# A change to a kernel

A Trainium2 kernel in raw Bass. Each change is traced through the code before it is run; then its result is given, and at the end why.

## The inputs

The reference program's inputs, by name, type and shape:

~~~text
x: float32 [4, 256, 256]
ctx_1024: float32 [4, 256, 128]
g_xattn: float32 [1]
g_ffn: float32 [1]
L0_xattn_Wq: float32 [128, 128]
L0_xattn_bq: float32 [128]
L0_xattn_Wk: float32 [128, 128]
L0_xattn_bk: float32 [128]
L0_ffn_gate_w: float32 [64, 256]
L0_ffn_mask_up_w: float32 [8, 256, 8]
L0_ffn_gate_proj_w: float32 [8, 176, 256]
L0_ffn_up_proj_w: float32 [8, 176, 256]
L0_ffn_down_proj_w: float32 [8, 256, 176]
L0_ffn_inv_map: int32 [8, 8]
~~~

## The kernel

This version passes the check below. Parts that the changes do not touch are left out, as marked.

~~~python
from contextlib import ExitStack
import numpy as np
import concourse.bass as bass
from concourse import mybir
ALU = mybir.AluOpType
ACT = mybir.ActivationFunctionType
AX = mybir.AxisListType
F32 = mybir.dt.float32
F16 = mybir.dt.float16
I32 = mybir.dt.int32
P = 128
B, L, D = 4, 256, 256
C = 128
E, G, GS, INNER = 64, 8, 8, 176
T = B * L // P
TB = L // P
KD = D // P
CH = 512
NCH = B * L // CH
TC = CH // P
BC = CH // L
GI = G * INNER
NJ = GI // P
SG = 5
# ... lines 25 to 31 stand in the diff
def mu_segments():
    out = []
# ... lines 34 to 40 left out
K_ID, K_NEG, K_IOTA, K_END = 0, P, P + 1, P + 2
def constants():
    c = np.zeros((P, K_END), np.float32)
    c[:, K_ID:K_ID + P] = np.eye(P)
# ... lines 45 to 56 stand in the diff
        def sem(name):
            return ctx.enter_context(nc.semaphore(name))
        ctx_sb = sb("ctx_sb", [P, B * L])
        wqk_sb, bqk_sb = sb("wqk_sb", [P, 2, C]), sb("bqk_sb", [P, 2])
        gates_sb, tg = sb("gates_sb", [P, 2]), sb("tg", [P, 2])
        cst = sb("cst", [P, K_END])
        x_sb = sb("x_sb", [P, T, D])
# ... lines 64 to 68 left out
        down_hl = sb("down_hl", [P, NJ, 2, D], F16)
# ... lines 70 to 74 left out
        mu_hi = sb("mu_hi", [P, 2, 2, INNER], F16)
        mu = sb("mu", [P, 2, GI], F16)
# ... lines 77 to 94 stand in the diff
        top8 = sb("top8", [P, T, 8])
        weT = sb("weT", [E, B * L])
        fexp, live = score, rest
# ... lines 98 to 135 stand in the diff
        s_wlo = [[sem(f"{name}{piece}_lo_ready") for piece in range(2)] for name in ("gate", "up")]
# ... lines 137 to 143 stand in the diff
        dve_step, pool_step = sem("dve_step"), sem("pool_step")
        SEG = mu_segments()
        DOWN_PIECES = [(n * NJ // 4, (n + 1) * NJ // 4) for n in range(4)]
        MU_BANK = (4, 5)
        WARM_UP = 34
        ident = cst[:, K_ID:K_ID + P]
        neg_mu = cst[:, K_NEG:K_NEG + 1]
        xv = x.rearrange("b (t p) d -> p (b t) d", p=P)
# ... lines 152 to 156 left out
        def _(sp):
            def weights(w, piece):
                name, src = (("gate", gateT), ("up", upT))[w]
# ... lines 160 to 179 stand in the diff
            sp.wait_ge(s_st, 16 * T)
        @block.tensor
        def _(pe):
            def split_mm(dst, lhi, llo, rhi, rlo, start, stop):
                pe.matmul(dst, lhi, rhi, start=start, stop=False)
                pe.matmul(dst, lhi, rlo, start=False, stop=False)
# ... lines 186 to 193 stand in the diff
                    i = pe.matmul(bank[ENERGY[b]][:, t * L:(t + 1) * L], qT[:, m:m + P], kT[:, b * L:(b + 1) * L],
                                  start=True, stop=True)
                i.then_inc(s_e, 1)
            def transpose_batch(b, src, dst_bank, done):
                for k in range(KD):
                    for t in range(TB):
# ... lines 200 to 222 stand in the diff
                pe.wait_ge(s_x2lo, BC * (ch + 1))
# ... lines 224 to 231 left out
            def we_transpose(ch):
                pe.wait_ge(s_we, ch + 1)
                for t in range(TC):
                    i = pe.transpose(bank[ROUTE_T][0:E, t * P:(t + 1) * P], we[:, ch * TC + t, :], ident)
                i.then_inc(s_weT, 1)
            def gather(ch):
# ... lines 238 to 244 left out
                i.then_inc(s_fl, 1)
            def stack_transpose(ch):
# ... lines 247 to 265 stand in the diff
                if n >= 2:
# ... lines 267 to 273 left out
            def tile_x(ch, w, c, par, used):
                if used is not None:
                    pe.wait_ge((s_silu, s_a)[w], used)
# ... lines 277 to 280 left out
            def tile_soft(ch, w, c, s, par):
# ... lines 282 to 295 stand in the diff
            pe.wait_ge(ld["wqk"], 16)
            pe.wait_ge(ld["ctx0"], 16)
            project(0)
            pe.wait_ge(s_kc, 1)
# ... lines 300 to 311 stand in the diff
            pe.wait_ge(s_kc, 2)
            pe.wait_ge(s_qc, 2)
            energy(2)
            energy(3)
# ... lines 316 to 367 stand in the diff
                        unit(1, 2 * i + h, s, (NJ + h) % 2, NJ + 2 * i + h - 1)
            unit(1, NJ - 1, 1, (2 * NJ - 1) % 2, 2 * NJ - 2)
            def down_tile(t, h, used):
# ... lines 371 to 382 stand in the diff
            pe.wait_ge(s_ahi, NJ)
            pe.wait_ge(s_alo, NJ)
# ... lines 385 to 389 left out
            pe.wait_ge(s_ahi, NCH * NJ)
            pe.wait_ge(s_alo, NCH * NJ)
# ... lines 392 to 395 left out
        def _(act):
            act.dma_start(ctx_sb[:, 0:CH], ctxT[:, 0:CH]).then_inc(ld["ctx0"], 16)
# ... lines 398 to 404 stand in the diff
                for t in range(b * TB, (b + 1) * TB):
                    act.activation(att[:, t, :], bank[ENERGY[b]][:, (t % TB) * L:(t % TB + 1) * L], ACT.Exp,
                                   bias=rmax[:, t:t + 1], accum_out=rsum[:, t:t + 1]).then_inc(s_exp, 1)
# ... lines 408 to 423 stand in the diff
                    n = ch * TC + t
                    act.activation(score[:, n, :], bank[ROUTE][:, t * E:(t + 1) * E], ACT.Exp,
                                   bias=lmax[:, n:n + 1], accum_out=lsum[:, n:n + 1]).then_inc(s_lexp, 1)
            def weT_copy(ch):
                act.wait_ge(s_weT, ch + 1)
                act.copy(weT[:, ch * CH:(ch + 1) * CH], bank[ROUTE_T][0:E, :]).then_inc(s_weTc, 1)
            def flat_exp(ch):
                act.wait_ge(s_fl, ch + 1)
                act.activation(fexp[:, ch * TC:(ch + 1) * TC, :].rearrange("p t e -> p (t e)"),
# ... lines 433 to 444 stand in the diff
                act.copy(w_hi[w][:, :, cols], w32[w][:, :, cols]).then_inc(s_whi[w], 1)
            def down_hi(n):
                c = slice(*DOWN_PIECES[n])
                act.copy(down_hl[:, c, 0, :], down32[:, c, :]).then_inc(s_dhi, 1)
            def mu_high(n):
# ... lines 450 to 452 left out
                    act.wait_ge(s_mu, n - 1)
# ... lines 454 to 524 stand in the diff
                    n = 2 * i + (NJ + h)
# ... lines 526 to 528 left out
        def _(pool):
            def clear(tile):
                return pool.memset(tile.bitcast(F32) if tile.dtype == F16 else tile, 0.0)
            def reciprocal_root(var, rstd, src, b, batches, ready, done):
                r = slice(b * TB, (b + batches) * TB)
                pool.wait_ge(ready, b + batches)
                step(pool.tensor_scalar(var[:, r], src[:, r, 1], EPS, None, ALU.add))
                pool.tensor_tensor(rstd[:, r], var[:, r], half[:, 0:batches * TB], ALU.pow).then_inc(done, batches)
            steps = [0]
            def step(instruction):
                steps[0] += 1
                instruction.then_inc(pool_step, 1)
                pool.wait_ge(pool_step, steps[0])
            def weight_lo(w, piece, k):
                pool.wait_ge(s_whi[w], piece + 1)
# ... lines 544 to 554 stand in the diff
                    pool.tensor_scalar(att[:, t, :], att[:, t, :], rinv[:, t:t + 1], tg[:, 0:1],
                                       ALU.mult, ALU.mult).then_inc(s_att[b // BC], 1)
            def activation_low(n, c, par, tok):
# ... lines 558 to 570 stand in the diff
            for pad, mask in ((pad_hi, mask_hi), (pad_lo, mask_lo)):
                for s, first in ((0, 0), (1, 1)):
                    for k in range(KD):
                        g0 = BASE[s] + first
                        dst = pad[:, k, s, :].rearrange("p (g w) -> p g w", w=P)[:, first:SG, 0:3 * COPY]
                        dst = dst.rearrange("p g (r c) -> p g r c", r=3)[:, :, :, 0:GS]
# ... lines 577 to 582 stand in the diff
            step(pool.tensor_tensor(inv_f[:, :], inv_f[:, :], inv_n[:, :], ALU.add))
            step(pool.tensor_scalar(inv_f[:, :], inv_f[:, :], 0.0, float(E - 1), ALU.max, ALU.min))
# ... lines 585 to 610 stand in the diff
                                       ALU.subtract).then_inc(s_dlo, 1)
# ... lines 612 to 617 left out
        def _(dve):
            steps = [0]
            def step(instruction):
                steps[0] += 1
                instruction.then_inc(dve_step, 1)
                dve.wait_ge(dve_step, steps[0])
# ... lines 624 to 630 left out
                i.then_inc(done, 1)
# ... lines 632 to 645 stand in the diff
                dve.tensor_reduce(rmax[:, b * TB:(b + 1) * TB],
                                  bank[ENERGY[b]][:, :].rearrange("p (t n) -> p t n", t=TB), AX.X, ALU.max,
                                  negate=True).then_inc(s_rmax, 1)
            def sum_reciprocal(b):
                dve.wait_ge(s_exp, (b + 1) * TB)
                dve.reciprocal(rinv[:, b * TB:(b + 1) * TB], rsum[:, b * TB:(b + 1) * TB]).then_inc(s_rinv, 1)
            def scale_att(b):
                sum_reciprocal(b)
                dve.wait_ge(s_rinv, b + 1)
                for t in range(b * TB, (b + 1) * TB):
# ... lines 656 to 665 stand in the diff
                for t in range(b * TB, (b + 1) * TB):
                    i = dve.tensor_scalar(xh2[:, t, :], x_sb[:, t, :], mv2[:, t, 0:1], rstd2[:, t:t + 1],
                                          ALU.subtract, ALU.mult)
                i.then_inc(s_xh2, 1)
# ... lines 670 to 676 stand in the diff
                dve.tensor_reduce(lmax[:, ch * TC:(ch + 1) * TC],
                                  bank[ROUTE][:, 0:TC * E].rearrange("p (t e) -> p t e", t=TC), AX.X, ALU.max,
                                  negate=True).then_inc(s_lmax, 1)
            def top_scores(ch):
                r, tiles = slice(ch * TC, (ch + 1) * TC), range(ch * TC, (ch + 1) * TC)
                dve.wait_ge(s_lexp, (ch + 1) * TC)
# ... lines 683 to 689 left out
                for t in tiles:
# ... lines 691 to 715 stand in the diff
                    i = dve.tensor_copy(stk[:, r, s, COPY:2 * COPY], src)
# ... lines 717 to 725 stand in the diff
                dve.tensor_tensor(w_lo[w][:, k, cols], w32[w][:, k, cols], w_hi[w][:, k, cols],
                                  ALU.subtract).then_inc(s_wlo[w][piece], 1)
            def mu_stack(n):
                s, slot, a, z = SEG[n]
                dve.wait_ge(s_muhi, n + 1)
                dve.scalar_tensor_tensor(mu[:, :, a:z], mu_hi[:, n % 2, :, 0:z - a], neg_mu,
# ... lines 732 to 810 stand in the diff
           L0_ffn_mask_up_w, L0_ffn_gate_proj_w, L0_ffn_up_proj_w, L0_ffn_down_proj_w, L0_ffn_inv_map):
    import concourse.bacc as bacc
    from concourse.bass_utils import run_bass_kernel_spmd
    inv = np.ascontiguousarray(L0_ffn_inv_map).reshape(-1)
    if inv.dtype.itemsize == 8:
        inv = inv.view(np.int32)[::2]
# ... lines 817 to 822 stand in the diff
        "gateT": np.asarray(L0_ffn_gate_proj_w).reshape(GI, D).T,
        "upT": np.asarray(L0_ffn_up_proj_w).reshape(GI, D).T,
        "downT": np.asarray(L0_ffn_down_proj_w).transpose(0, 2, 1).reshape(GI, D),
        "maskgwT": np.concatenate([np.asarray(L0_ffn_mask_up_w).transpose(1, 0, 2).reshape(D, E),
# ... lines 827 to 833 stand in the diff
    args = [nc.dram_tensor(k, v.shape, mybir.dt.from_np(v.dtype), kind="ExternalInput").ap()
# ... lines 835 to 839 left out
~~~

## The check

Each version is built for the chip and then run in the instruction-level simulator with its race detector on. The run must end, and the outputs must be finite and agree with the reference within bounds. A version can fail by a data race, a semaphore race, a deadlock, NaN or inf, wrong values, a read of memory that it has not written, or a refusal by the build. The simulator fills memory that was never written with NaN and refuses most reads of bytes that still belong to an earlier tile. The race detector takes semaphore waits and drains, with what follows from them, as order. Queue order serves between TensorE's matmuls and transposes, except in the row-tile case below; on another engine it does not order a compute instruction's write after an earlier compute instruction's read, whatever the distance. It also counts as data races, when nothing orders them, two engines on one PSUM bank and 32-partition quadrant, reads included; two matmuls from different row tiles of one tiling mode into one bank and quadrant; and two Pool instructions in which different Q7 cores both read or both write the same 16 partitions, the cores being counted from each operand's start partition. A wait on an engine's compute instruction covers its earlier compute instructions. Most reads of SBUF or PSUM bytes last written under another tensor's name are refused, padding included.

## Change 1, to the kernel above

~~~diff
--- before.py
+++ after.py
@@ -25,7 +25,6 @@
 COPY = SG * GS
 BASE = (0, G - SG)
 SPLIT = 6
-SC_SCALE = 256.0
 EPS = 1e-5
 TINY = 2.0 ** -40
 EDGE = SPLIT * P
@@ -45,12 +44,12 @@
     c[COPY:2 * COPY, K_NEG] = -1.0
     c[:, K_IOTA] = np.arange(P)
     return c
-def indicator():
-    c = np.zeros((2 * G, GI), np.float32)
-    for r in range(2 * G):
-        c[r, r % G * INNER:(r % G + 1) * INNER] = 1.0 / SC_SCALE
-    return c
-def block_kernel(nc, ctxT, x, wqkT, bqk, gates, gateT, upT, downT, maskgwT, inv_map, consts, ind, out):
+def scalar_pieces(c):
+    first, edge = c * P // INNER, (c * P // INNER + 1) * INNER - c * P
+    if edge < P:
+        return (first, 0, edge), (first + 1, edge, P)
+    return (first, 0, P // 2), (first, P // 2, P)
+def block_kernel(nc, ctxT, x, xT, wqkT, bqk, gates, gateT, upT, downT, maskgwT, inv_map, consts, out):
     with ExitStack() as ctx:
         def sb(name, shape, dt=F32):
             return ctx.enter_context(nc.sbuf_tensor(name, shape, dt))
@@ -77,18 +76,17 @@
         inv_i, inv_f, inv_n = sb("inv_i", [E, E], I32), sb("inv_f", [E, E]), sb("inv_n", [E, E])
         onehot = sb("onehot", [E, E])
         id16 = sb("id16", [P, P], F16)
-        ind32, ind16 = sb("ind32", [2 * G, GI]), sb("ind16", [P, GI], F16)
         qT, kT = sb("qT", [P, B * L]), sb("kT", [P, B * L])
-        xh1 = sb("xh1", [P, T, D])
         stats, mv = sb("stats", [P, TC, 6]), sb("mv", [P, T, 2])
         stats2, mv2 = sb("stats2", [P, TC, 6]), sb("mv2", [P, T, 2])
         half = sb("half", [P, TC])
         var1, rstd1 = sb("var1", [P, T]), sb("rstd1", [P, T])
+        mr1, shift1 = sb("mr1", [P, T]), sb("shift1", [P, T])
         var2, rstd2 = sb("var2", [P, T]), sb("rstd2", [P, T])
         rmax, rsum, rinv = sb("rmax", [P, T]), sb("rsum", [P, T]), sb("rinv", [P, T])
         att = sb("att", [P, T, L])
-        xh1T, attT = sb("xh1T", [P, 2, TB, L]), sb("attT", [P, B, TB, L])
-        xh2 = xh1
+        xT_sb, attT = sb("xT_sb", [P, KD, B * L]), sb("attT", [P, B, TB, L])
+        xh2 = sb("xh2", [P, T, D])
         xT_hi, xT_lo = sb("xT_hi", [P, KD, B * L], F16), sb("xT_lo", [P, KD, B * L], F16)
         lmax, lsum, linv = sb("lmax", [P, T]), sb("lsum", [P, T]), sb("linv", [P, T])
         score, rest, we = sb("score", [P, T, E]), sb("rest", [P, T, E]), sb("we", [P, T, E])
@@ -98,38 +96,39 @@
         den, dinv, scal = sb("den", [P, T, G]), sb("dinv", [P, T, G]), sb("scal", [P, T, G])
         soft = sb("soft", [P, T, E])
         stk = sb("stk", [P, T, 2, P], F16)
-        sck = sb("sck", [P, T, 2 * G], F16)
         stkT = sb("stkT", [P, 2, B * L], F16)
-        sckT = sb("sckT", [P, B * L], F16)
+        scalT = sb("scalT", [G, B * L])
+        scal_rows = sb("scal_rows", [P, 2, CH])
         warm, unused = sb("warm", [P, P], F16), sb("unused", [P, 2])
         silu, act32 = sb("silu", [P, 2, CH]), sb("act32", [P, 2, CH])
         a_hi = w_all[:, :].bitcast(F16).rearrange("p (c n) -> p c n", c=NJ)
         a_lo = sb("a_lo", [P, NJ, B * L], F16)
         bank = [ctx.enter_context(nc.psum_tensor(f"bank{i}", [P, 512], F32)) for i in range(8)]
-        QK = (4, 5)
+        QK = ((4, 5), (6, 7))
         ENERGY = (0, 2, 1, 3)
-        XH1T = (1, 3, 1, 3)
-        MIX = (0, 2, 6, 7)
+        MIX = (0, 2, 1, 3)
+        XH2T = (0, 2, 6, 7)
         ROUTE, ROUTE_T = 6, 7
-        GATE, UP, SCAL = (0, 1), (2, 3), (4, 5)
-        ld = {n: sem("ld_" + n) for n in ("ctx0", "ctx1", "wqk", "bqk", "gates", "cst", "ind", "x0", "x1", "mg", "inv",
+        GATE, UP = (0, 1), (2, 3)
+        ld = {n: sem("ld_" + n) for n in ("ctx0", "ctx1", "wqk", "bqk", "gates", "cst", "x0", "x1", "xT0", "xT1", "mg", "inv",
                                            "gate0", "gate1", "up0", "up1", "down")}
         s_mv1, s_mv2, s_rstd2 = sem("mv1_ready"), sem("mv2_ready"), sem("rstd2_ready")
         s_stk0, s_warm = sem("stack_ends_cleared"), sem("warm_cleared")
-        s_zero, s_id16, s_ind16 = sem("zeroed"), sem("id16_ready"), sem("ind16_ready")
+        s_id16 = sem("id16_ready")
+        s_sc, s_scT, s_scTc = sem("scalars_ready"), sem("scalarsT_ready"), sem("scalarsT_copied")
+        s_rows = [sem(f"scalar_rows{par}") for par in range(2)]
         s_tg = sem("gates_tanh")
         s_q, s_k, s_qc, s_kc = sem("q_ready"), sem("k_ready"), sem("q_copied"), sem("k_copied")
         s_rstd1, s_rinv = sem("rstd1_ready"), sem("rinv_ready")
-        s_xh1 = [sem(f"chunk{ch}_xh1_ready") for ch in range(NCH)]
+        s_shift, s_xc = sem("shift1_ready"), sem("x_shifted")
         s_e, s_rmax, s_exp = sem("energy_ready"), sem("rowmax_ready"), sem("exp_ready")
         s_att = [sem(f"chunk{ch}_att_ready") for ch in range(NCH)]
         s_attT, s_attTc = sem("attT_ready"), sem("attT_copied")
-        s_xhT, s_xhTc = sem("xh1T_ready"), sem("xh1T_copied")
         s_xm, s_x1, s_xh2 = sem("xm_ready"), sem("x1_ready"), sem("xh2_ready")
         s_x2T, s_x2hi, s_x2lo = sem("xh2T_ready"), sem("xT_hi_ready"), sem("xT_lo_ready")
         s_lg, s_lmax, s_lexp, s_we = sem("logits_ready"), sem("lmax_ready"), sem("lexp_ready"), sem("we_ready")
         s_weT, s_weTc = sem("weT_ready"), sem("weT_copied")
-        s_fl, s_fexp = sem("flat_ready"), sem("fexp_ready")
+        s_fl, s_fexp, s_dinv = sem("flat_ready"), sem("fexp_ready"), sem("dinv_ready")
         s_stk, s_stT, s_stTc = sem("stack_ready"), sem("stackT_ready"), sem("stackT_copied")
         s_onehot = sem("onehot_ready")
         s_whi = [sem("gate_hi_ready"), sem("up_hi_ready")]
@@ -137,7 +136,7 @@
         s_dhi, s_dlo = sem("down_hi_ready"), sem("down_lo_ready")
         s_mghi, s_mglo, s_pad = sem("mask_gw_hi_ready"), sem("mask_gw_lo_ready"), sem("pad_ready")
         s_mup, s_muhi, s_mu = sem("mu_psum_ready"), sem("mu_hi_ready"), sem("mu_ready")
-        s_g, s_u, s_sc = sem("g_ready"), sem("u_ready"), sem("sc_ready")
+        s_g, s_u = sem("g_ready"), sem("u_ready")
         s_silu, s_a, s_ahi, s_alo = sem("silu_ready"), sem("act_ready"), sem("a_hi_ready"), sem("a_lo_ready")
         s_prod, s_y0 = sem("silu_up_ready"), sem("y0_added")
         s_y, s_out, s_st = sem("y_ready"), sem("out_ready"), sem("stored")
@@ -160,20 +159,32 @@
                 cols = (slice(0, EDGE), slice(EDGE, GI))[piece]
                 sp.dma_start(w32[w][:, :, cols], src.rearrange("(k p) j -> p k j", p=P)[:, :, cols]
                              ).then_inc(ld[f"{name}{piece}"], 16)
+            xTv = xT.rearrange("(k p) n -> p k n", p=P)
             sp.dma_start(wqk_sb[:, :, :], wqkT.rearrange("p (w c) -> p w c", w=2)).then_inc(ld["wqk"], 16)
-            sp.dma_start(x_sb[:, 0:TC, :], xv[:, 0:TC, :]).then_inc(ld["x0"], 16)
             sp.dma_start(gates_sb[:, :], gates.partition_broadcast(P)).then_inc(ld["gates"], 16)
             sp.dma_start(mg32[:, :, :], maskgwT.rearrange("(k p) e -> p k e", p=P)).then_inc(ld["mg"], 16)
-            sp.dma_start(cst[:, :], consts).then_inc(ld["cst"], 16)
+            sp.dma_start(x_sb[:, 0:TC, :], xv[:, 0:TC, :]).then_inc(ld["x0"], 16)
             weights(0, 0)
             sp.dma_start(ctx_sb[:, CH:], ctxT[:, CH:]).then_inc(ld["ctx1"], 16)
+            sp.dma_start(cst[:, :], consts).then_inc(ld["cst"], 16)
+            sp.dma_start(xT_sb[:, :, 0:CH], xTv[:, :, 0:CH]).then_inc(ld["xT0"], 16)
             sp.dma_start(inv_i[:, :], inv_map.partition_broadcast(E)).then_inc(ld["inv"], 16)
             weights(1, 0)
             sp.dma_start(x_sb[:, TC:T, :], xv[:, TC:T, :]).then_inc(ld["x1"], 16)
             weights(0, 1)
             weights(1, 1)
-            sp.dma_start(ind32[:, :], ind).then_inc(ld["ind"], 16)
+            sp.dma_start(xT_sb[:, :, CH:], xTv[:, :, CH:]).then_inc(ld["xT1"], 16)
             sp.dma_start(down32[:, :, :], downT.rearrange("(c p) d -> p c d", p=P)).then_inc(ld["down"], 16)
+            for n in range(NCH * NJ):
+                ch, c = n // NJ, n % NJ
+                if c == 0:
+                    sp.wait_ge(s_scTc, ch + 1)
+                if n >= 2:
+                    sp.wait_ge(s_prod, n - 1)
+                for g, a, z in scalar_pieces(c):
+                    row = scalT[g:g + 1, ch * CH:(ch + 1) * CH].rearrange("g (a n) -> g a n", a=1)
+                    sp.dma_start(scal_rows[a:z, n % 2, :],
+                                 row.to_broadcast([1, z - a, CH])).then_inc(s_rows[n % 2], 16)
             with sp.Fori(0, T) as t:
                 sp.wait_ge(s_out, t + 1)
                 sp.dma_start(ov[:, bass.ds(t, 1), :], x_sb[:, bass.ds(t, 1), :]).then_inc(s_st, 16)
@@ -186,8 +197,8 @@
                 return pe.matmul(dst, llo, rhi, start=False, stop=stop)
             def project(ch):
                 n = slice(ch * CH, (ch + 1) * CH)
-                pe.matmul(bank[QK[1]][:, :], wqk_sb[:, 1, :], ctx_sb[:, n], start=True, stop=True).then_inc(s_k, 1)
-                pe.matmul(bank[QK[0]][:, :], wqk_sb[:, 0, :], ctx_sb[:, n], start=True, stop=True).then_inc(s_q, 1)
+                pe.matmul(bank[QK[ch][1]][:, :], wqk_sb[:, 1, :], ctx_sb[:, n], start=True, stop=True).then_inc(s_k, 1)
+                pe.matmul(bank[QK[ch][0]][:, :], wqk_sb[:, 0, :], ctx_sb[:, n], start=True, stop=True).then_inc(s_q, 1)
             def energy(b):
                 for t in range(TB):
                     m = b * L + t * P
@@ -200,23 +211,22 @@
                         i = pe.transpose(dst_bank[:, k * L + t * P:k * L + (t + 1) * P],
                                          src[:, b * TB + t, k * P:(k + 1) * P], ident)
                 i.then_inc(done, 1)
-            def xh1_transpose(b):
-                pe.wait_ge(s_xh1[b // BC], TB * (b % BC + 1))
-                transpose_batch(b, xh1, bank[XH1T[b]], s_xhT)
             def att_transpose(b):
                 pe.wait_ge(s_att[b // BC], TB * (b % BC + 1))
                 transpose_batch(b, att, bank[ENERGY[b]], s_attT)
             def mix(b):
                 pe.wait_ge(s_attTc, b + 1)
-                pe.wait_ge(s_xhTc, b + 1)
+                if b % BC == 0:
+                    pe.wait_ge(ld[f"xT{b // BC}"], 16)
                 for t in range(TB):
+                    n = b * L + t * P
                     for k in range(KD):
-                        i = pe.matmul(bank[MIX[b]][:, t * L:(t + 1) * L], xh1T[:, b % 2, k, t * P:(t + 1) * P],
+                        i = pe.matmul(bank[MIX[b]][:, t * L:(t + 1) * L], xT_sb[:, k, n:n + P],
                                       attT[:, b, k, :], start=(k == 0), stop=(k == KD - 1))
                 i.then_inc(s_xm, 1)
             def xh2_transpose(b):
                 pe.wait_ge(s_xh2, b + 1)
-                transpose_batch(b, xh2, bank[MIX[b]], s_x2T)
+                transpose_batch(b, xh2, bank[XH2T[b]], s_x2T)
             def logits(ch):
                 if ch == 0:
                     pe.wait_ge(s_mglo, 1)
@@ -247,19 +257,23 @@
                 if ch == 0:
                     pe.wait_ge(s_id16, 1)
                 pe.wait_ge(s_stk, ch + 1)
-                dst, dst_sc = bank[ROUTE_T][:, :].bitcast(F16), bank[ROUTE][:, :].bitcast(F16)
+                dst = bank[ROUTE_T][:, :].bitcast(F16)
                 for t in range(TC):
                     for s in range(2):
-                        pe.transpose(dst[:, s * CH + t * P:s * CH + (t + 1) * P], stk[:, ch * TC + t, s, :],
-                                     id16[:, :])
-                    i = pe.transpose(dst_sc[0:2 * G, t * P:(t + 1) * P], sck[:, ch * TC + t, :], id16[:, :])
+                        i = pe.transpose(dst[:, s * CH + t * P:s * CH + (t + 1) * P], stk[:, ch * TC + t, s, :],
+                                         id16[:, :])
                 i.then_inc(s_stT, 1)
+            def scalar_transpose(ch):
+                pe.wait_ge(s_sc, ch + 1)
+                for t in range(TC):
+                    i = pe.transpose(bank[ROUTE][0:G, t * P:(t + 1) * P], scal[:, ch * TC + t, :], ident)
+                i.then_inc(s_scT, 1)
             def mu_segment(n):
                 s, slot, a, z = SEG[n]
                 if n == 0:
                     pe.wait_ge(s_pad, 2)
-                    pe.wait_ge(s_qc, 2)
-                    pe.wait_ge(s_kc, 2)
+                    pe.wait_ge(s_qc, 1)
+                    pe.wait_ge(s_kc, 1)
                 if n in (0, SG):
                     for w in range(2):
                         pe.wait_ge(s_wlo[w][s], KD)
@@ -282,14 +296,10 @@
                 n, col = slice(ch * CH, (ch + 1) * CH), bass.ds(c * P, P)
                 pe.matmul(bank[(GATE, UP)[w][par]][:, :], mu[:, w, col], stkT[:, s, n],
                           start=False, stop=True).then_inc((s_g, s_u)[w], 1)
-            def tile_scalar(ch, c, par):
-                n, col = slice(ch * CH, (ch + 1) * CH), bass.ds(c * P, P)
-                pe.matmul(bank[SCAL[par]][:, :], ind16[:, col], sckT[:, n], start=True, stop=True).then_inc(s_sc, 1)
             def unit(ch, c, s, par, used):
                 for w in range(2):
                     tile_x(ch, w, c, par, used)
                     tile_soft(ch, w, c, s, par)
-                tile_scalar(ch, c, par)
             pe.wait_ge(s_warm, 1)
             for _ in range(WARM_UP):
                 pe.matmul(bank[7][:, 0:P], warm[:, :], warm[:, :], start=True, stop=True)
@@ -300,12 +310,10 @@
             pe.wait_ge(s_qc, 1)
             energy(0)
             energy(1)
-            pe.wait_ge(ld["cst"], 16)
-            xh1_transpose(0)
             pe.wait_ge(ld["ctx1"], 16)
             project(1)
+            pe.wait_ge(ld["cst"], 16)
             att_transpose(0)
-            xh1_transpose(1)
             att_transpose(1)
             mix(0)
             mix(1)
@@ -316,52 +324,53 @@
             xh2_transpose(0)
             xh2_transpose(1)
             logits(0)
-            pe.wait_ge(s_wlo[0][0], KD)
             tile_x(0, 0, 0, 0, None)
-            pe.wait_ge(s_wlo[1][0], KD)
             tile_x(0, 1, 0, 0, None)
             mu_segment(0)
             mu_segment(1)
             we_transpose(0)
-            pe.wait_ge(s_exp, 3 * TB)
-            xh1_transpose(2)
+            att_transpose(2)
+            att_transpose(3)
+            gather(0)
             mu_segment(2)
-            gather(0)
-            pe.wait_ge(s_exp, 4 * TB)
-            xh1_transpose(3)
             mu_segment(3)
+            mix(2)
             mu_segment(4)
-            pe.wait_ge(s_xhTc, 3)
-            att_transpose(2)
-            pe.wait_ge(s_xhTc, 4)
-            att_transpose(3)
+            scalar_transpose(0)
+            mix(3)
             mu_segment(5)
-            pe.wait_ge(s_attTc, 3)
-            tile_x(0, 0, 1, 1, None)
-            pe.wait_ge(s_attTc, 4)
-            tile_x(0, 1, 1, 1, None)
+            stack_transpose(0)
             mu_segment(6)
-            stack_transpose(0)
             mu_segment(7)
             mu_segment(8)
-            pe.wait_ge(s_ind16, 1)
+            pe.wait_ge(s_stTc, 1)
+            tile_soft(0, 0, 0, 0, 0)
+            tile_soft(0, 1, 0, 0, 0)
+            pe.wait_ge(s_x1, 3)
+            tile_x(0, 0, 1, 1, None)
             pe.wait_ge(s_mu, len(SEG))
-            pe.wait_ge(s_stTc, 2)
-            for c in range(2):
-                for w in range(2):
-                    tile_soft(0, w, c, 0, c)
-                tile_scalar(0, c, c)
+            tile_soft(0, 0, 1, 0, 1)
+            pe.wait_ge(s_x1, 4)
+            tile_x(0, 1, 1, 1, None)
+            tile_soft(0, 1, 1, 0, 1)
             for c in range(1, NJ):
                 if c >= 2:
                     unit(0, c, int(c >= SPLIT), c % 2, c - 1)
-                if c in (1, 4):
-                    for b in (2, 3):
-                        (mix if c == 1 else xh2_transpose)(b)
-                elif c in (5, 7, 8):
-                    (logits, we_transpose, gather)[(5, 7, 8).index(c)](1)
-                elif c == 10:
+                if c == 1:
+                    pe.wait_ge(s_scTc, 1)
+                    xh2_transpose(2)
+                    xh2_transpose(3)
+                elif c == 2:
+                    logits(1)
+                elif c == 5:
+                    we_transpose(1)
+                elif c == 6:
+                    gather(1)
+                elif c == 8:
+                    scalar_transpose(1)
+                elif c == 9:
                     stack_transpose(1)
-            pe.wait_ge(s_stTc, 4)
+            pe.wait_ge(s_stTc, 2)
             for s, first, last in ((0, 0, SPLIT // 2), (1, SPLIT // 2, NJ // 2)):
                 with pe.Fori(first, last) as i:
                     for h in range(2):
@@ -371,12 +380,9 @@
                 if used is not None:
                     pe.wait_ge(s_out, used)
                 tok = bass.ds(t * P, P)
-                dst = bank[6 + h]
                 for c in range(NJ):
-                    pe.matmul(dst[:, :], a_hi[:, c, tok], down_hl[:, c, :, :].rearrange("p a d -> p (a d)"),
-                              start=(c == 0), stop=False)
-                    y = pe.matmul(dst[:, 0:D], a_lo[:, c, tok], down_hl[:, c, 0, :],
-                                  start=False, stop=(c == NJ - 1))
+                    y = split_mm(bank[6 + h][:, 0:D], a_hi[:, c, tok], a_lo[:, c, tok],
+                                 down_hl[:, c, 0, :], down_hl[:, c, 1, :], c == 0, c == NJ - 1)
                 y.then_inc(s_y, 1)
             pe.wait_ge(s_dhi, len(DOWN_PIECES))
             pe.wait_ge(s_dlo, len(DOWN_PIECES))
@@ -398,7 +404,7 @@
             act.dma_start(bqk_sb[:, :], bqk).then_inc(ld["bqk"], 16)
             def q_copy(ch):
                 act.wait_ge(s_q, ch + 1)
-                act.activation(qT[:, ch * CH:(ch + 1) * CH], bank[QK[0]][:, :], ACT.Identity,
+                act.activation(qT[:, ch * CH:(ch + 1) * CH], bank[QK[ch][0]][:, :], ACT.Identity,
                                bias=bqk_sb[:, 0:1]).then_inc(s_qc, 1)
             def exps(b):
                 act.wait_ge(s_rmax, b + 1)
@@ -408,16 +414,16 @@
             def attT_copy(b):
                 act.wait_ge(s_attT, b + 1)
                 act.copy(attT[:, b, :, :].rearrange("p k m -> p (k m)"), bank[ENERGY[b]][:, :]).then_inc(s_attTc, 1)
-            def xh1T_copy(b):
-                act.wait_ge(s_xhT, b + 1)
-                if b >= 2:
-                    act.wait_ge(s_xm, b - 1)
-                act.copy(xh1T[:, b % 2, :, :].rearrange("p k n -> p (k n)"), bank[XH1T[b]][:, :]
-                         ).then_inc(s_xhTc, 1)
+            def shift_x(b):
+                if b % BC == 0:
+                    act.wait_ge(s_shift, b // BC + 1)
+                for t in range(b * TB, (b + 1) * TB):
+                    i = act.activation(x_sb[:, t, :], x_sb[:, t, :], ACT.Identity, bias=shift1[:, t:t + 1])
+                i.then_inc(s_xc, 1)
             def x2_hi(b):
                 act.wait_ge(s_x2T, b + 1)
                 act.copy(xT_hi[:, :, b * L:(b + 1) * L],
-                         bank[MIX[b]][:, :].rearrange("p (k n) -> p k n", k=KD)).then_inc(s_x2hi, 1)
+                         bank[XH2T[b]][:, :].rearrange("p (k n) -> p k n", k=KD)).then_inc(s_x2hi, 1)
             def logit_exps(ch):
                 act.wait_ge(s_lmax, ch + 1)
                 for t in range(TC):
@@ -433,12 +439,11 @@
                                bank[ROUTE][:, 0:TC * E], ACT.Exp).then_inc(s_fexp, 1)
             def stack_copy(ch):
                 act.wait_ge(s_stT, ch + 1)
-                n = slice(ch * CH, (ch + 1) * CH)
-                act.copy(stkT[:, :, n], bank[ROUTE_T][:, :].bitcast(F16).rearrange("p (s n) -> p s n", s=2)
-                         ).then_inc(s_stTc, 1)
-                if ch == 0:
-                    act.wait_ge(s_zero, 1)
-                act.copy(sckT[0:2 * G, n], bank[ROUTE][:, :].bitcast(F16)[0:2 * G, 0:CH]).then_inc(s_stTc, 1)
+                act.copy(stkT[:, :, ch * CH:(ch + 1) * CH],
+                         bank[ROUTE_T][:, :].bitcast(F16).rearrange("p (s n) -> p s n", s=2)).then_inc(s_stTc, 1)
+            def scalar_copy(ch):
+                act.wait_ge(s_scT, ch + 1)
+                act.copy(scalT[:, ch * CH:(ch + 1) * CH], bank[ROUTE][0:G, :]).then_inc(s_scTc, 1)
             def weight_hi(w, piece):
                 act.wait_ge(ld[f"{('gate', 'up')[w]}{piece}"], 16)
                 cols = (slice(0, EDGE), slice(EDGE, GI))[piece]
@@ -454,71 +459,80 @@
                 act.copy(mu_hi[:, n % 2, :, 0:z - a],
                          bank[MU_BANK[n % 2]][:, 0:2 * INNER].rearrange("p (w j) -> p w j", w=2)[:, :, 0:z - a]
                          ).then_inc(s_muhi, 1)
-            def activate(n, c, par, tok, used):
+            def gate_silu(n, par, used):
                 act.wait_ge(s_g, n + 1)
                 if used is not None:
                     act.wait_ge(s_a, used)
                 act.activation(silu[:, par, :], bank[GATE[par]][:, :], ACT.Silu).then_inc(s_silu, 1)
+            def activation_high(n, c, par, tok):
                 act.wait_ge(s_a, n + 1)
                 act.copy(a_hi[:, c, tok], act32[:, par, :]).then_inc(s_ahi, 1)
+            def activate(n, c, par, tok, used):
+                gate_silu(n, par, used)
+                activation_high(n, c, par, tok)
             act.wait_ge(s_warm, 1)
             act.activation(unused[:, :], warm[:, 0:2], ACT.Tanh)
-            act.wait_ge(ld["bqk"], 16)
-            q_copy(0)
             act.wait_ge(ld["gates"], 16)
             act.activation(tg[:, :], gates_sb[:, :], ACT.Tanh).then_inc(s_tg, 1)
             act.wait_ge(ld["mg"], 16)
             act.copy(mg_hi[:, :, :], mg32[:, :, :]).then_inc(s_mghi, 1)
+            act.wait_ge(ld["bqk"], 16)
+            q_copy(0)
+            weight_hi(0, 0)
             exps(0)
             exps(1)
-            xh1T_copy(0)
             attT_copy(0)
-            xh1T_copy(1)
             attT_copy(1)
-            weight_hi(0, 0)
             q_copy(1)
+            shift_x(0)
             weight_hi(1, 0)
+            shift_x(1)
             weight_hi(0, 1)
+            weight_hi(1, 1)
             x2_hi(0)
+            exps(2)
             x2_hi(1)
-            exps(2)
-            weight_hi(1, 1)
-            logit_exps(0)
             exps(3)
             act.wait_ge(ld["cst"], 16)
             act.copy(id16[:, :], ident).then_inc(s_id16, 1)
+            logit_exps(0)
             mu_high(0)
             mu_high(1)
             weT_copy(0)
-            xh1T_copy(2)
-            mu_high(2)
-            flat_exp(0)
-            xh1T_copy(3)
-            act.wait_ge(ld["ind"], 16)
-            act.wait_ge(s_zero, 2)
-            act.copy(ind16[0:2 * G, :], ind32[:, :]).then_inc(s_ind16, 1)
-            mu_high(3)
-            mu_high(4)
             attT_copy(2)
             attT_copy(3)
+            flat_exp(0)
+            mu_high(2)
+            mu_high(3)
+            shift_x(2)
+            mu_high(4)
+            scalar_copy(0)
+            shift_x(3)
             mu_high(5)
+            stack_copy(0)
             mu_high(6)
-            stack_copy(0)
             mu_high(7)
             mu_high(8)
             for c in range(NJ):
-                activate(c, c, c % 2, slice(0, CH), c - 1 if c >= 2 else None)
-                if c == 4:
-                    for b in (2, 3):
-                        x2_hi(b)
-                elif c in (5, 7, 8):
-                    (logit_exps, weT_copy, flat_exp)[(5, 7, 8).index(c)](1)
+                gate_silu(c, c % 2, c - 1 if c >= 2 else None)
+                if c == 1:
+                    x2_hi(2)
+                    x2_hi(3)
+                elif c == 3:
+                    logit_exps(1)
+                elif c == 5:
+                    weT_copy(1)
+                elif c == 7:
+                    flat_exp(1)
+                elif c == 9:
+                    scalar_copy(1)
                 elif c == 10:
                     stack_copy(1)
-                if c < len(DOWN_PIECES):
+                activation_high(c, c, c % 2, slice(0, CH))
+                if c % 2 == 0 and c // 2 < len(DOWN_PIECES):
                     if c == 0:
                         act.wait_ge(ld["down"], 16)
-                    down_hi(c)
+                    down_hi(c // 2)
             tok1 = slice(CH, 2 * CH)
             with act.Fori(0, NJ // 2) as i:
                 for h in range(2):
@@ -544,11 +558,15 @@
                 cols = (slice(0, EDGE), slice(EDGE, GI))[piece]
                 pool.tensor_tensor(w_lo[w][:, k, cols], w32[w][:, k, cols], w_hi[w][:, k, cols],
                                    ALU.subtract).then_inc(s_wlo[w][piece], 1)
-            def normalise1(b):
-                pool.wait_ge(s_rstd1, b + 1)
-                for t in range(b * TB, (b + 1) * TB):
-                    pool.tensor_scalar(xh1[:, t, :], x_sb[:, t, :], mv[:, t, 0:1], rstd1[:, t:t + 1],
-                                       ALU.subtract, ALU.mult).then_inc(s_xh1[b // BC], 1)
+            def shifts(ch):
+                r = slice(ch * TC, (ch + 1) * TC)
+                reciprocal_root(var1, rstd1, mv, ch * BC, BC, s_mv1, s_rstd1)
+                pool.wait_ge(s_rstd1, BC * (ch + 1))
+                step(pool.tensor_tensor(mr1[:, r], rstd1[:, r], mv[:, r, 0], ALU.mult))
+                if ch == 0:
+                    pool.wait_ge(s_tg, 1)
+                pool.tensor_scalar(shift1[:, r], mr1[:, r], tg[:, 0:1], -1.0, ALU.mult, ALU.mult
+                                   ).then_inc(s_shift, 1)
             def scale_att(b):
                 pool.wait_ge(s_rinv, b + 1)
                 for t in range(b * TB, (b + 1) * TB):
@@ -558,13 +576,10 @@
                 pool.wait_ge(s_ahi, n + 1)
                 pool.tensor_tensor(a_lo[:, c, tok], act32[:, par, :], a_hi[:, c, tok],
                                    ALU.subtract).then_inc(s_alo, 1)
-            clear(sckT[:, :]).then_inc(s_zero, 1)
             step(pool.memset(half[:, :], -0.5))
             clear(pad_hi[:, :, :, :].rearrange("p k s w -> p (k s w)"))
             step(clear(pad_lo[:, :, :, :].rearrange("p k s w -> p (k s w)")))
             pool.memset(stk[:, :, :, 3 * COPY:], 0.0).then_inc(s_stk0, 1)
-            reciprocal_root(var1, rstd1, mv, 0, 1, s_mv1, s_rstd1)
-            reciprocal_root(var1, rstd1, mv, 1, 1, s_mv1, s_rstd1)
             pool.wait_ge(s_mghi, 1)
             pool.tensor_tensor(mg_lo[:, :, :], mg32[:, :, :], mg_hi[:, :, :], ALU.subtract).then_inc(s_mglo, 1)
             pool.wait_ge(s_mglo, 1)
@@ -577,6 +592,7 @@
                         src = mask[:, k, g0 * GS:(g0 + SG - first) * GS].rearrange("p (g a i) -> p g a i", a=1, i=GS)
                         i = pool.tensor_copy(dst, src.to_broadcast([P, SG - first, 3, GS]))
                 i.then_inc(s_pad, 1)
+            shifts(0)
             pool.wait_ge(ld["inv"], 16)
             step(pool.tensor_copy(inv_f[:, :], inv_i[:, :]))
             step(pool.tensor_scalar(inv_n[:, :], inv_f[:, :], 0.0, float(E), ALU.is_lt, ALU.mult))
@@ -585,26 +601,23 @@
             pool.wait_ge(ld["cst"], 16)
             pool.tensor_scalar(onehot[:, :], inv_f[:, :], cst[0:E, K_IOTA:K_IOTA + 1], None,
                                ALU.is_equal).then_inc(s_onehot, 1)
-            weight_lo(0, 0, 0)
             reciprocal_root(var2, rstd2, mv2, 0, 1, s_mv2, s_rstd2)
             reciprocal_root(var2, rstd2, mv2, 1, 1, s_mv2, s_rstd2)
-            weight_lo(0, 0, 1)
-            reciprocal_root(var1, rstd1, mv, 2, 2, s_mv1, s_rstd1)
+            weight_lo(1, 0, 0)
+            weight_lo(1, 0, 1)
+            scale_att(2)
+            scale_att(3)
             weight_lo(0, 1, 0)
             weight_lo(0, 1, 1)
-            normalise1(2)
             weight_lo(1, 1, 0)
             weight_lo(1, 1, 1)
-            normalise1(3)
-            scale_att(2)
-            scale_att(3)
-            clear(ind16[:, :]).then_inc(s_zero, 1)
+            shifts(1)
             for c in range(NJ):
-                if c in (2, 3):
-                    reciprocal_root(var2, rstd2, mv2, c, 1, s_mv2, s_rstd2)
+                if c == 0:
+                    reciprocal_root(var2, rstd2, mv2, 2, 2, s_mv2, s_rstd2)
                 activation_low(c, c, c % 2, slice(0, CH))
-                if 4 <= c < 4 + len(DOWN_PIECES):
-                    n = c - 4
+                if c % 2 and c // 2 < len(DOWN_PIECES):
+                    n = c // 2
                     pool.wait_ge(s_dhi, n + 1)
                     d = slice(*DOWN_PIECES[n])
                     pool.tensor_tensor(down_hl[:, d, 1, :], down32[:, d, :], down_hl[:, d, 0, :],
@@ -632,14 +645,9 @@
             def statistics1(b):
                 dve.wait_ge(ld[f"x{b // BC}"], 16)
                 statistics(mv, stats, b, s_mv1)
-            def normalise1(b):
-                dve.wait_ge(s_rstd1, b + 1)
-                for t in range(b * TB, (b + 1) * TB):
-                    dve.tensor_scalar(xh1[:, t, :], x_sb[:, t, :], mv[:, t, 0:1], rstd1[:, t:t + 1],
-                                      ALU.subtract, ALU.mult).then_inc(s_xh1[b // BC], 1)
             def k_copy(ch):
                 dve.wait_ge(s_k, ch + 1)
-                dve.tensor_scalar(kT[:, ch * CH:(ch + 1) * CH], bank[QK[1]][:, :], bqk_sb[:, 1:2], None,
+                dve.tensor_scalar(kT[:, ch * CH:(ch + 1) * CH], bank[QK[ch][1]][:, :], bqk_sb[:, 1:2], None,
                                   ALU.add).then_inc(s_kc, 1)
             def row_max(b):
                 dve.wait_ge(s_e, b + 1)
@@ -656,10 +664,16 @@
                     dve.tensor_scalar(att[:, t, :], att[:, t, :], rinv[:, t:t + 1], tg[:, 0:1],
                                       ALU.mult, ALU.mult).then_inc(s_att[b // BC], 1)
             def residual(b):
-                r = slice(b * TB, (b + 1) * TB)
+                if b % BC == 0:
+                    dve.wait_ge(s_rstd1, b + BC)
+                dve.wait_ge(s_xc, b + 1)
                 dve.wait_ge(s_xm, b + 1)
-                step(dve.tensor_tensor(x_sb[:, r, :].rearrange("p t d -> p (t d)"), bank[MIX[b]][:, :],
-                                       x_sb[:, r, :].rearrange("p t d -> p (t d)"), ALU.add))
+                for t in range(b * TB, (b + 1) * TB):
+                    i = dve.scalar_tensor_tensor(x_sb[:, t, :], bank[MIX[b]][:, (t % TB) * L:(t % TB + 1) * L],
+                                                 rstd1[:, t:t + 1], x_sb[:, t, :], ALU.mult, ALU.add)
+                i.then_inc(s_x1, 1)
+            def statistics2(b):
+                dve.wait_ge(s_x1, b + 1)
                 statistics(mv2, stats2, b, s_mv2)
             def normalise2(b):
                 dve.wait_ge(s_rstd2, b + 1)
@@ -670,7 +684,7 @@
             def x2_lo(b):
                 dve.wait_ge(s_x2hi, b + 1)
                 dve.tensor_tensor(xT_lo[:, :, b * L:(b + 1) * L],
-                                  bank[MIX[b]][:, :].rearrange("p (k n) -> p k n", k=KD),
+                                  bank[XH2T[b]][:, :].rearrange("p (k n) -> p k n", k=KD),
                                   xT_hi[:, :, b * L:(b + 1) * L], ALU.subtract).then_inc(s_x2lo, 1)
             def logit_max(ch):
                 dve.wait_ge(s_lg, ch + 1)
@@ -691,25 +705,28 @@
                     i = dve.match_replace(rest[:, t, :], top8[:, t, :], score[:, t, :], 0.0)
                 step(i)
                 dve.tensor_tensor(we[:, r, :], score[:, r, :], rest[:, r, :], ALU.subtract).then_inc(s_we, 1)
+            def grouped(tile, r):
+                return tile[:, r, :].rearrange("p t (g i) -> p (t g) i", i=GS)
             def slot_softmax(ch):
                 r = slice(ch * TC, (ch + 1) * TC)
                 flat = bank[ROUTE][:, 0:TC * E]
-                def grouped(tile):
-                    return tile[:, r, :].rearrange("p t (g i) -> p (t g) i", i=GS)
                 def flattened(tile):
                     return tile[:, r, :].rearrange("p t e -> p (t e)")
                 dve.wait_ge(s_fexp, ch + 1)
                 step(dve.tensor_scalar(flattened(live), flat, 0.0, TINY, ALU.not_equal, ALU.max))
-                dve.tensor_reduce(flattened(scal), flat.rearrange("p (g i) -> p g i", i=GS), AX.X, ALU.add)
+                dve.tensor_reduce(flattened(scal), flat.rearrange("p (g i) -> p g i", i=GS), AX.X, ALU.add
+                                  ).then_inc(s_sc, 1)
                 step(dve.tensor_tensor(fexp[:, r, :], fexp[:, r, :], live[:, r, :], ALU.mult))
-                step(dve.tensor_reduce(flattened(den), grouped(fexp), AX.X, ALU.add))
-                step(dve.reciprocal(dinv[:, r, :], den[:, r, :]))
-                step(dve.tensor_tensor(grouped(soft), grouped(fexp),
+                step(dve.tensor_reduce(flattened(den), grouped(fexp, r), AX.X, ALU.add))
+                dve.reciprocal(dinv[:, r, :], den[:, r, :]).then_inc(s_dinv, 1)
+            def make_stacks(ch):
+                r = slice(ch * TC, (ch + 1) * TC)
+                dve.wait_ge(s_dinv, ch + 1)
+                step(dve.tensor_tensor(grouped(soft, r), grouped(fexp, r),
                                        dinv[:, r, :].rearrange("p t (g a) -> p (t g) a", a=1)
                                        .to_broadcast([P, TC * G, GS]), ALU.mult))
                 if ch == 0:
                     dve.wait_ge(s_stk0, 1)
-                dve.tensor_scalar(sck[:, r, 0:G], scal[:, r, :], SC_SCALE, None, ALU.mult)
                 for s in range(2):
                     src = soft[:, r, BASE[s] * GS:BASE[s] * GS + COPY]
                     dve.tensor_copy(stk[:, r, s, 0:COPY], src)
@@ -717,9 +734,9 @@
                 step(i)
                 for s in range(2):
                     src = soft[:, r, BASE[s] * GS:BASE[s] * GS + COPY]
-                    dve.tensor_tensor(stk[:, r, s, 2 * COPY:3 * COPY], src, stk[:, r, s, 0:COPY], ALU.subtract)
-                dve.scalar_tensor_tensor(sck[:, r, G:2 * G], scal[:, r, :], SC_SCALE, sck[:, r, 0:G],
-                                         ALU.mult, ALU.subtract).then_inc(s_stk, 1)
+                    i = dve.tensor_tensor(stk[:, r, s, 2 * COPY:3 * COPY], src, stk[:, r, s, 0:COPY],
+                                          ALU.subtract)
+                i.then_inc(s_stk, 1)
             def weight_lo(w, piece, k):
                 dve.wait_ge(s_whi[w], piece + 1)
                 cols = (slice(0, EDGE), slice(EDGE, GI))[piece]
@@ -732,79 +749,86 @@
                                          bank[MU_BANK[n % 2]][:, 0:2 * INNER]
                                          .rearrange("p (w j) -> p w j", w=2)[:, :, 0:z - a],
                                          ALU.mult, ALU.add).then_inc(s_mu, 1)
-            def multiply(n, par, low):
+            def multiply(n, par, rows, low):
                 dve.wait_ge(s_silu, n + 1)
-                dve.wait_ge(s_u, n + 1)
-                dve.tensor_tensor(silu[:, par, :], silu[:, par, :], bank[UP[par]][:, :], ALU.mult
+                dve.wait_ge(s_rows[par], 32 * rows)
+                dve.tensor_tensor(silu[:, par, :], silu[:, par, :], scal_rows[:, par, :], ALU.mult
                                   ).then_inc(s_prod, 1)
                 dve.wait_ge(s_prod, n + 1)
-                dve.wait_ge(s_sc, n + 1)
+                dve.wait_ge(s_u, n + 1)
                 if low is not None:
                     dve.wait_ge(s_ahi, low)
                     dve.wait_ge(s_alo, low)
-                dve.tensor_tensor(act32[:, par, :], silu[:, par, :], bank[SCAL[par]][:, :], ALU.mult
+                dve.tensor_tensor(act32[:, par, :], silu[:, par, :], bank[UP[par]][:, :], ALU.mult
                                   ).then_inc(s_a, 1)
             dve.memset(warm[:, :].bitcast(F32), 0.0).then_inc(s_warm, 1)
-            statistics1(0)
             dve.wait_ge(ld["bqk"], 16)
             k_copy(0)
+            statistics1(0)
             statistics1(1)
             row_max(0)
-            normalise1(0)
             row_max(1)
             dve.wait_ge(s_tg, 1)
             scale_att(0)
-            normalise1(1)
             scale_att(1)
             k_copy(1)
-            statistics1(2)
+            weight_lo(0, 0, 0)
+            weight_lo(0, 0, 1)
             residual(0)
+            statistics2(0)
             residual(1)
+            statistics2(1)
             normalise2(0)
-            statistics1(3)
+            row_max(2)
             normalise2(1)
             x2_lo(0)
-            row_max(2)
+            row_max(3)
             x2_lo(1)
-            weight_lo(1, 0, 0)
-            weight_lo(1, 0, 1)
+            sum_reciprocal(2)
+            statistics1(2)
             logit_max(0)
-            row_max(3)
-            sum_reciprocal(2)
+            sum_reciprocal(3)
+            statistics1(3)
             top_scores(0)
-            sum_reciprocal(3)
-            for n in range(4):
-                mu_stack(n)
+            mu_stack(0)
+            mu_stack(1)
+            mu_stack(2)
             slot_softmax(0)
-            for n in range(4, len(SEG)):
-                mu_stack(n)
+            mu_stack(3)
+            residual(2)
+            mu_stack(4)
+            make_stacks(0)
+            mu_stack(5)
+            residual(3)
+            statistics2(2)
+            mu_stack(6)
+            mu_stack(7)
+            statistics2(3)
+            mu_stack(8)
             for c in range(NJ):
-                multiply(c, c % 2, c - 1 if c >= 2 else None)
-                if c in (1, 2):
-                    residual(c + 1)
-                elif c in (3, 4):
+                multiply(c, c % 2, c // 2 + 1, c - 1 if c >= 2 else None)
+                if c in (0, 1):
                     for b in (2, 3):
-                        {3: normalise2, 4: x2_lo}[c](b)
-                elif c == 5:
+                        (normalise2, x2_lo)[c](b)
+                elif c == 2:
                     logit_max(1)
-                elif c == 6:
+                elif c == 3:
                     top_scores(1)
-                elif c == 9:
+                elif c == 7:
                     slot_softmax(1)
+                elif c == 8:
+                    make_stacks(1)
             with dve.Fori(0, NJ // 2) as i:
                 for h in range(2):
                     n = 2 * i + (NJ + h)
-                    multiply(n, (NJ + h) % 2, n - 1)
-            multiply(2 * NJ - 1, (2 * NJ - 1) % 2, 2 * NJ - 2)
+                    multiply(n, (NJ + h) % 2, i + ((NJ + h) // 2 + 1), n - 1)
+            multiply(2 * NJ - 1, (2 * NJ - 1) % 2, NJ, 2 * NJ - 2)
             with dve.Fori(0, T // 2) as i:
                 for h in range(2):
                     t = 2 * i + h
                     row = x_sb[:, bass.ds(t, 1), :].rearrange("p t d -> p (t d)")
                     dve.wait_ge(s_y, t + 1)
                     dve.scalar_tensor_tensor(row, bank[6 + h][:, 0:D], tg[:, 1:2], row,
-                                             ALU.mult, ALU.add).then_inc(s_y0, 1)
-                    dve.wait_ge(s_y0, t + 1)
-                    dve.scalar_tensor_tensor(row, bank[6 + h][:, D:2 * D], tg[:, 1:2], row,
                                              ALU.mult, ALU.add).then_inc(s_out, 1)
 _OUT = ((B, L, D), "float32")
 def kernel(x, ctx_1024, g_xattn, g_ffn, L0_xattn_Wq, L0_xattn_bq, L0_xattn_Wk, L0_xattn_bk, L0_ffn_gate_w,
@@ -817,6 +841,7 @@
     arrays = {
         "ctxT": np.asarray(ctx_1024).reshape(B * L, C).T,
         "x": np.asarray(x),
+        "xT": np.asarray(x).reshape(B * L, D).T,
         "wqkT": np.concatenate([np.asarray(L0_xattn_Wq).T, np.asarray(L0_xattn_Wk).T], 1),
         "bqk": np.stack([np.asarray(L0_xattn_bq), np.asarray(L0_xattn_bk)], 1),
         "gates": np.concatenate([np.asarray(g_xattn), np.asarray(g_ffn)]),
@@ -827,7 +852,6 @@
                                    np.asarray(L0_ffn_gate_w).T], 1),
         "inv_map": inv,
         "consts": constants(),
-        "ind": indicator(),
     }
     arrays = {f"in_{k}": np.ascontiguousarray(v) for k, v in arrays.items()}
     nc = bacc.Bacc("TRN2", target_bir_lowering=False, num_devices=1)
~~~

### Trace

1. Hunks in order.
- `SC_SCALE` and `indicator` go. `scalar_pieces` comes. `block_kernel` loses `ind` and gains `xT`.
- Tensors: `ind32`, `ind16`, `xh1`, `xh1T`, `sck`, `sckT` go. `mr1`, `shift1`, `xT_sb`, own `xh2`, `scalT`, `scal_rows` come.
- Banks: `QK` is a pair per chunk, `MIX` is (0,2,1,3), `XH2T` is (0,2,6,7), `SCAL` goes.
- Semaphores: `s_sc` is reused; `s_scT`, `s_scTc`, `s_rows`, `s_shift`, `s_xc`, `s_dinv` are new.
- SP: loads are reordered, `xT` is loaded, and 22 units of two row broadcasts are added.
- PE: `xh1_transpose` goes, `mix` reads `xT_sb`, `scalar_transpose` is new, two `s_wlo` waits go, and the order changes. Down projection uses `split_mm`.
- ACT: `shift_x`, `scalar_copy`, split `activate`, new order.
- Pool: `shifts`, new order, with `weight_lo(1, 0, *)` moved in and `weight_lo(0, 0, *)` out.
- DVE: `residual` uses `scalar_tensor_tensor`, statistics are split off, `make_stacks` is split off, `multiply` is reordered, and final adds become one.

2. Is the folded normalisation right? `mix` gives x times att-transposed, with att rows scaled to sum to `tg[0]`. The wanted term is rstd·(x·attT) − rstd·mean·tg. `shift1` is mr1·tg·(−1), with mr1 = rstd·mean. `shift_x` adds it and `residual` adds bank·rstd. The algebra agrees. `xT_sb[:, k, n:n + P]` with n = b·L + t·P matches the token layout of `x_sb`.

3. Is `x_sb` ordered? `statistics1` waits for the load and increments `s_mv1`. `shifts(0)` waits `s_mv1` ≥ 2, adds 2 to `s_rstd1`, waits for it, then increments `s_shift`. `shift_x(0)` waits that. `residual(0)` waits `s_rstd1` ≥ 2, `s_xc` ≥ 1 and `s_xm` ≥ 1. For b = 2 the values are 4, 3 and 3. Each link is an explicit wait.

4. Row pieces: NJ = 11. c = 0 has edge 176, giving (0,0,64),(0,64,128). c = 1 has edge 48, giving (0,0,48),(1,48,128). c = 10 has first 7 and edge 128, giving two halves of group 7. There are always two DMAs, so 32 per unit.

The waits are 32·(n//2+1): n = 0 needs 32 on `s_rows[0]`; n = 11 needs i + 11//2 + 1 = 6 units on parity 1 (1,3,5,7,9,11); n = 12 needs 7; n = 21 needs 11. All counts fit.

Can two units of one parity be in flight? Unit n waits `s_prod` ≥ n−1, which is the product of unit n−2, and that product waited for its full 32. The Trainium skill, under why a DMA increments by 16, warns of two transfers on one semaphore; here only the full total of both is awaited. The broadcast source keeps its partition in dim 0 and repeats in a later dim, which names no other partition.

5. PSUM reuse. `project(1)` uses 7 and 6 after warm-up on 7, the same engine. `logits(0)` on bank 6 follows `s_qc` ≥ 2 and `s_kc` ≥ 2. `energy(2)` and `energy(3)` take banks 1 and 3 fresh. `att_transpose` waits for `s_att`, which follows `s_exp`. `tile_x(0, 0, 1, 1, None)` writes bank 1 after `s_x1` ≥ 3, and the up tile writes bank 3 after `s_x1` ≥ 4. `xh2_transpose(2)` in bank 6 follows `s_scTc` ≥ 1, and bank 7 follows `s_stTc` ≥ 1. `scalar_transpose` in bank 6 waits for `s_sc`, set by the second of DVE's two reads of that bank. These are closed.

6. The removed PE waits: `pe.wait_ge(s_wlo[0][0], KD)` and `pe.wait_ge(s_wlo[1][0], KD)` stood before `tile_x(0, 0, 0, 0, None)` and `tile_x(0, 1, 0, 0, None)`. Four lines of `tile_x` are left out; the call-site waits show that column 0 of the projections' low parts is what it consumes. Do other waits replace them?

For w = 0, `weight_lo(0, 0, 0)` and `(0, 0, 1)` are now on DVE before `residual(0)`. PE has waited `s_xh2` ≥ 1 in `xh2_transpose(0)`, set by a later DVE instruction. Since a wait covers the engine's earlier instructions, the gate low part is ordered.

The high parts: `weight_hi(1, 0)` precedes `x2_hi(0)` on ACT; DVE waits `s_x2hi`, and PE waits `s_x2lo`. Ordered too.

7. For w = 1 the low part is on Pool:
`reciprocal_root(var2, rstd2, mv2, 1, 1, s_mv2, s_rstd2)`
`weight_lo(1, 0, 0)`
`weight_lo(1, 0, 1)`
`scale_att(2)`.

What Pool progress has PE learned by `tile_x(0, 1, 0, 0, None)`? `xh2_transpose(1)` waits `s_xh2` ≥ 2; DVE's `normalise2(1)` waits `s_rstd2` ≥ 2. That is the Pool instruction just before `weight_lo(1, 0, 0)`, so it covers neither low write.

`logits(0)` waits `s_mglo` ≥ 1, far earlier on Pool, and `s_x2lo` ≥ 2. DVE up to `x2_lo(1)` runs `row_max(2)`, `normalise2(1)`, `x2_lo(0)`, `row_max(3)`; these wait on `s_e`, `s_rstd2`, `s_x2hi`. ACT up to `x2_hi(1)` waits `s_rmax` and `s_x2T`, with Pool reaching it only through `s_shift`, which is earlier. `energy(2)` and `energy(3)` wait on `s_kc` and `s_qc`. None comes after Pool's `weight_lo(1, 0, *)`.

The waits `pe.wait_ge(s_wlo[w][s], KD)` sit in `mu_segment(0)`, issued after both `tile_x` calls. `att_transpose(2)`, which would learn of the later `scale_att(2)`, is later still.

So PE's read of `w_lo[1]` piece 0 and Pool's write of it have no order.

8. Could the read come before the write in time? Each Pool subtraction covers 768 elements at about 2.6 cycles, near 1.7 µs, and two take about 3.4 µs. Meanwhile PE still needs `normalise2(1)`, the transposes, `x2_hi(1)`, `x2_lo(1)`, `logits(0)` and a gate tile. The write probably lands in time, so the data may be right; the pair stays unordered on every schedule.

9. Later hazards. `a_hi` overlays the float32 weights; its first write follows `s_a` ≥ 1, which needs `s_u` ≥ 1 from a PE tile after the waits of `mu_segment(0)` and `mu_segment(SG)`, which together cover all low parts. Closed. `silu` is rewritten after `s_a` ≥ n−1. Closed.

Circular waits: `residual(2)` needs `mix(2)`, issued after `mu_segment(3)`, which needs only stacks 0 and 1. `shift_x(2)` needs `shifts(1)`, which needs `s_mv1` ≥ 4 from `statistics1(3)`, earlier on DVE. `scalar_copy(0)` needs a transpose after `mu_segment(4)`, which needs `mu_stack(2)`. No cycle appears.

Space grows by about 1.5 KiB per partition: 16,448 bytes come and 14,848 go, `xh2` replacing `xh1`. The total cannot be formed.

10. Weighing: the one certain fault is the up projection's low part, written by Pool and read by PE before any covering wait. The forecast is a data race on `w_lo[1]`, columns of piece 0. A read of unwritten bytes is the less likely face of the same gap, if PE outruns Pool.

Verdict before the run: it fails with a data race (chance of passing: 8 in 100).

### Result

The version failed with a data race.

~~~text
RaceCondition: Single-core race (core 0)
READ(up_lo) without proper synchronization with prior op WRITE(up_lo) which is Pool instruction #32, but this READ is only synchronized with Pool instructions through #31.
Prior Instruction I-1587 :  PL TensorTensor wait:S[up_hi_ready]>=1 out=[dt.float16@up_lo_set:[[2816, 128], [1, 768]]] in=[dt.float32@w_all_set+2816:[[5632, 128], [1, 768]], dt.float16@up_hi_set:[[2816, 128], [1, 768]]] op=AluOpType.subtract  update:S[up0_lo_ready]++1
Current Instruction I-285 :  PE Matmult out=[dt.float32@bank2_set:[[512, 128], [1, 512]]] in=[dt.float16@xT_hi_set:[[2048, 128], [1, 512]], dt.float16@up_lo_set:[[2816, 128], [1, 128]]] start_tensor_calc=False stop_tensor_calc=False tile_size=(128, 128) tile_position=(0, 0) 
~~~

## Trying a fix

Steps 6 and 7 already found this fault. I-1587 is the `up_lo` subtraction of `weight_lo(1, 0, 1)`, Pool #32; I-285 is PE's up matmul into bank 2, ordered only through #31. The repair must restore the deleted wait for both low parts, `s_wlo[1][0]` at `KD`.

~~~diff
--- before.py
+++ after.py
@@ -326,4 +326,5 @@
             logits(0)
             tile_x(0, 0, 0, 0, None)
+            pe.wait_ge(s_wlo[1][0], KD)
             tile_x(0, 1, 0, 0, None)
             mu_segment(0)
~~~

The wait counts the two Pool subtractions, so both low parts precede the up tile. The gate tile needs none: its DVE writes precede `s_xh2`. No cycle follows: Pool's subtractions need `weight_hi(1, 0)` and the batch 1 root, which depend on nothing PE issues after this point. No space or count changes. The remaining risk is a later race or value error that this first report hid, or one in a left-out line. Chance of passing: 87 in 100.

The patched version passed the check.

The run confirms that the restored wait clears the race and that no further fault shows; the patched version was not run on a chip. The patch cures the fault and gives up only the up tile's start ahead of Pool's two subtractions. The cause misnames I-1587, "`weight_lo(1, 0, 1)`": its output has no offset in `up_lo` and its input starts at 2816, so it is `weight_lo(1, 0, 0)`. Moving the tile behind `mu_segment(0)` would likely mend it too.

## Why change 1 failed

The deciding rule, from the check, is that a read on one engine of bytes written on another needs a wait that covers the write. Before the change both call-site waits on `s_wlo` gave that order directly.

A chip is exposed too: the Trainium skill's architecture page says engines run in parallel, ordered only through semaphores, and calls unsynchronised access a real hazard. Whether PE would actually arrive first is not run.

The trace in hindsight. The forecast was right, and by the right cause. Step 7 decided it, and step 6 correctly cleared the gate half.

Step 7 goes too far where it says that Pool reaches ACT only through `s_shift`: `s_x2T` ≥ 2 follows `s_xh2` ≥ 2 and so carries `s_rstd2` ≥ 2 as well, which still ends one instruction before the first low write. The recounts agree: 32·(n//2+1), with 6 units at n = 11, 7 at n = 12 and 11 at n = 21; 16,448 against 14,848 bytes; and 768·2.6/1.2 near 1.7 µs.

Step 9's segment claims rest on left-out lines, the body under `if n >= 2:`. Step 8's "probably lands in time" is an estimate, not run. The build settles the doubt on space, and the patched version settles in the simulator those on cycles, `scal_rows` counts and PSUM reuse.

To carry over. When a change moves a producer to another engine and removes the consumer's wait, trace, for each operand separately, the last instruction of the new producer's engine that the remaining waits cover. A chain that ends one instruction before the write gives no order.
